# First edge pass: the extra one-hot is built straight from PSUM, and the source staging and spreading are rescheduled between VectorE and TensorE

A Trainium2 kernel in raw Bass, reviewed for correctness before it was run.

## The reference

~~~python
import numpy as np
import jax
import jax.numpy as jnp
def _softmax(x, axis=-1):
    return jax.nn.softmax(x, axis=axis)
def _gelu(x):
    return jax.nn.gelu(x, approximate=True)
def _silu(x):
    return jax.nn.silu(x)
def _sigmoid(x):
    return jax.nn.sigmoid(x)
def _layernorm(x, axis=-1, eps=1e-05):
    m = jnp.mean(x, axis=axis, keepdims=True)
    v = jnp.var(x, axis=axis, keepdims=True)
    return (x - m) / jnp.sqrt(v + eps)
def _scatter_add(tgt, idx, src, axis=0):
    return tgt.at[idx].add(src)
def _segment_sum(src, seg, n):
    return jax.ops.segment_sum(src, seg, n)
kernel_name = 'mk_gnn_preln_d2_gnn_r32_da268c'
def setup_inputs(seed: int=0):
    np.random.seed(seed)
    _w = jnp.asarray
    def _rec_inputs():
        import jax
        import jax.numpy as jnp
        _gk = jax.random.key(seed)
        x = -0.000202 + 1 * jax.random.normal(jax.random.fold_in(_gk, 1), (3125, 128), jnp.float32)
        _s = jax.random.randint(jax.random.fold_in(_gk, 2), (25000,), 0, 3125, jnp.int32)
        _d = jax.random.randint(jax.random.fold_in(_gk, 3), (25000,), 0, 3125, jnp.int32)
        _loop = jnp.arange(3125, dtype=jnp.int32)
        src = jnp.concatenate([_s, _d, _loop])
        dst = jnp.concatenate([_d, _s, _loop])
        _o = jnp.argsort(dst, stable=True)
        src = src[_o]
        dst = dst[_o]
        edge_attr_128 = -5.16925e-05 + 1.00005 * jax.random.normal(jax.random.fold_in(_gk, 13), (53125, 128), jnp.float32)
        return (x, src, dst, edge_attr_128)
    x, src, dst, edge_attr_128 = _rec_inputs()
    def _L0_gnn_setup():
        import jax
        import jax.numpy as jnp
        import numpy as np
        N_NODES = 50000
        N_EDGES = 50000
        D_IN = 128
        D_EDGE = 64
        D_NODE = 128
        key = jax.random.key(seed)
        ks = jax.random.split(key, 9)
        s = 0.05
        return {'node_features': jax.random.normal(ks[0], (N_NODES, D_IN), dtype=jnp.float32), 'W_fs': jax.random.normal(ks[1], (D_IN, D_EDGE), dtype=jnp.float32) * s, 'b_fs': jax.random.normal(ks[2], (D_EDGE,), dtype=jnp.float32) * s, 'W_gn': jax.random.normal(ks[3], (D_IN, D_NODE), dtype=jnp.float32) * s, 'b_gn': jax.random.normal(ks[4], (D_NODE,), dtype=jnp.float32) * s, 'W_gin': jax.random.normal(ks[5], (D_EDGE, D_NODE), dtype=jnp.float32) * s, 'b_gin': jax.random.normal(ks[6], (D_NODE,), dtype=jnp.float32) * s, 'senders': jax.random.randint(ks[7], (N_EDGES,), 0, N_NODES, dtype=jnp.int32), 'receivers': jax.random.randint(ks[8], (N_EDGES,), 0, N_NODES, dtype=jnp.int32)}
    _L0_gnn_all = _L0_gnn_setup()
    _L0_gnn_in = {k: v for k, v in _L0_gnn_all.items() if k in ('W_fs', 'b_fs', 'W_gn', 'b_gn', 'W_gin', 'b_gin')}
    del _L0_gnn_all
    def _L1_gnn_setup():
        import jax, jax.numpy as jnp
        import numpy as np
        N, E, B = (50000, 25000, 16)
        DX = DE = DU = DO = 128
        IN1 = 2 * DX + DE + DU
        IN2 = DX + DO + DU
        key = jax.random.key(seed)
        ks = jax.random.split(key, 9)
        x = jax.random.normal(ks[0], (N, DX), dtype=jnp.float32)
        edge_index = jax.random.randint(ks[1], (2, E), 0, N, dtype=jnp.int64)
        edge_attr = jax.random.normal(ks[2], (E, DE), dtype=jnp.float32)
        u = jax.random.normal(ks[3], (B, DU), dtype=jnp.float32)
        batch = jnp.sort(jax.random.randint(ks[4], (N,), 0, B, dtype=jnp.int64))
        W1 = jax.random.normal(ks[5], (DO, IN1), dtype=jnp.float32) / np.sqrt(IN1)
        b1 = jnp.zeros((DO,), dtype=jnp.float32)
        W2 = jax.random.normal(ks[6], (DO, IN2), dtype=jnp.float32) / np.sqrt(IN2)
        b2 = jnp.zeros((DO,), dtype=jnp.float32)
        return {'x': x, 'edge_index': edge_index, 'edge_attr': edge_attr, 'u': u, 'batch': batch, 'W1': W1, 'b1': b1, 'W2': W2, 'b2': b2}
    _L1_gnn_all = _L1_gnn_setup()
    _L1_gnn_in = {k: v for k, v in _L1_gnn_all.items() if k in ('u', 'W1', 'b1', 'W2', 'b2')}
    del _L1_gnn_all
    return {'x': x, 'src': src, 'dst': dst, 'edge_attr_128': edge_attr_128, 'L0_gnn_W_fs': _L0_gnn_in['W_fs'], 'L0_gnn_b_fs': _L0_gnn_in['b_fs'], 'L0_gnn_W_gn': _L0_gnn_in['W_gn'], 'L0_gnn_b_gn': _L0_gnn_in['b_gn'], 'L0_gnn_W_gin': _L0_gnn_in['W_gin'], 'L0_gnn_b_gin': _L0_gnn_in['b_gin'], 'L1_gnn_u': _L1_gnn_in['u'], 'L1_gnn_W1': _L1_gnn_in['W1'], 'L1_gnn_b1': _L1_gnn_in['b1'], 'L1_gnn_W2': _L1_gnn_in['W2'], 'L1_gnn_b2': _L1_gnn_in['b2']}
def reference(x, src, dst, edge_attr_128, L0_gnn_W_fs, L0_gnn_b_fs, L0_gnn_W_gn, L0_gnn_b_gn, L0_gnn_W_gin, L0_gnn_b_gin, L1_gnn_u, L1_gnn_W1, L1_gnn_b1, L1_gnn_W2, L1_gnn_b2):
    import jax
    import jax.numpy as jnp
    def _L0_gnn_ref(node_features, W_fs, b_fs, W_gn, b_gn, W_gin, b_gin, senders, receivers):
        import jax
        import jax.numpy as jnp
        import numpy as np
        N_NODES = 50000
        N_EDGES = 50000
        D_IN = 128
        D_EDGE = 64
        D_NODE = 128
        num_nodes = node_features.shape[0]
        proj = node_features @ W_fs + b_fs
        edges = jax.nn.relu(proj[senders])
        agg = jax.ops.segment_max(edges, receivers, num_segments=num_nodes)
        agg = jnp.where(jnp.isfinite(agg), agg, jnp.zeros((), dtype=agg.dtype))
        nodes = node_features @ W_gn + b_gn + (agg @ W_gin + b_gin)
        return nodes
    def _L1_gnn_ref(x, edge_index, edge_attr, u, batch, W1, b1, W2, b2):
        import jax, jax.numpy as jnp
        import numpy as np
        N, E, B = (50000, 25000, 16)
        DX = DE = DU = DO = 128
        IN1 = 2 * DX + DE + DU
        IN2 = DX + DO + DU
        col, row = (edge_index[0], edge_index[1])
        msg_in = jnp.concatenate([x[row], x[col], edge_attr, u[batch[row]]], axis=1)
        edge_messages = jax.nn.relu(msg_in @ W1.T + b1)
        aggregated = jax.ops.segment_sum(edge_messages, row, num_segments=x.shape[0])
        node_in = jnp.concatenate([x, aggregated, u[batch]], axis=1)
        return jax.nn.relu(node_in @ W2.T + b2)
    edge_index = jnp.stack([src, dst])
    batch0 = jnp.zeros((3125,), jnp.int32)
    h = jnp.maximum(_layernorm(x, axis=-1), 0.0)
    x = x + _L0_gnn_ref(h, L0_gnn_W_fs, L0_gnn_b_fs, L0_gnn_W_gn, L0_gnn_b_gn, L0_gnn_W_gin, L0_gnn_b_gin, src, dst)
    h = jnp.maximum(_layernorm(x, axis=-1), 0.0)
    x = x + _L1_gnn_ref(h, edge_index, edge_attr_128, L1_gnn_u, batch0, L1_gnn_W1, L1_gnn_b1, L1_gnn_W2, L1_gnn_b2)
    return x
_drawn_inputs = setup_inputs
def setup_inputs(seed=0):
    import zlib
    import numpy as np
    out = dict(_drawn_inputs(seed))
    spreads = {'L1_gnn_b1': (0.0, 0.1), 'L1_gnn_b2': (0.0, 0.391)}
    factors = {'L0_gnn_b_fs': 6.759}
    for name, (base, spread) in spreads.items():
        noise = np.random.default_rng([zlib.crc32(name.encode()), seed]).standard_normal(out[name].shape)
        drawn = base * np.exp(spread * noise) if base else spread * noise
        out[name] = jnp.asarray(drawn.astype(out[name].dtype))
    for name, factor in factors.items():
        out[name] = (out[name] * factor).astype(out[name].dtype)
    return out
~~~

## The kernel before

This version passed the check below.

Parts that the change does not touch are left out, as marked.

~~~python
import concourse.bass as bass
from concourse import mybir
from contextlib import ExitStack
N_NODES, N_EDGES, F, FE = 3125, 53125, 128, 64
P = 128
NT = -(-N_NODES // P)
NPAD = NT * P
TG = 4
GROUPS = [range(t, min(t + TG, NT)) for t in range(0, NT, TG)]
NG = len(GROUPS)
AHEAD = 2
LAG = 3
CH = 512
TPC = CH // P
RING = 4
RING2 = 8
NCH = -(-N_EDGES // (CH * RING2)) * RING2
EPAD = NCH * CH
HALF = EPAD // 2
NCH1 = NCH // 2
EC = EPAD // P
TPG = TPC - 1
NSPLIT = 3
QUARTERS = [range(NT * n // RING, NT * (n + 1) // RING) for n in range(RING)]
NHOT = NCH // RING - 1
HC = EC // NCH1
PAIR = 2
XTRA = NCH1 // RING - 1
XK = 1
XJ = TPG - 1
EPS = 1e-5
DST_PAD = NPAD
WARM_UP = (36, 24)
MID = 2048
SKIP = 1 << 17
def gnn_program(nc, x, src1, src_hot1, src2, src_hot2, dst, edge_t, w_fs, b_fs, w_gn, b_gn, w_gin, b_gin, u, w1_t, b1,
                w2_t, b2, out):
    fp32, bf16, i32, u8 = mybir.dt.float32, mybir.dt.bfloat16, mybir.dt.int32, mybir.dt.uint8
    fp16 = mybir.dt.float16
    ALU = mybir.AluOpType
    ACT = mybir.ActivationFunctionType
    with ExitStack() as ctx:
        def sb(name, shape, dt=fp32):
            return ctx.enter_context(nc.sbuf_tensor(name, shape, dt))
        def sem(name):
            return ctx.enter_context(nc.semaphore(name))
        def sems(name, n):
            return [sem(f"{name}{i}") for i in range(n)]
        p_tab = nc.dram_tensor("p_tab", (NPAD, FE), fp32).ap()
        b_tab = nc.dram_tensor("b_tab", (NPAD, F), fp32).ap()
        same_dram = nc.dram_tensor("same_dram", (1, EPAD), u8).ap()
        max_rows = nc.dram_tensor("max_rows", (HALF, 2 * FE), fp32).ap()
        seed_rows = nc.dram_tensor("seed_rows", (EPAD, F), fp32).ap()
        sum_rows = nc.dram_tensor("sum_rows", (EPAD, F), fp32).ap()
# ... lines 55 to 61 left out
        ident_bf = sb("ident_bf", [P, P], bf16)
        ident_h = sb("ident_h", [P, P], fp16)
        zeros_bf = sb("zeros_bf", [P, P], bf16)
        eps = sb("eps", [P, 1])
# ... lines 66 to 86 left out
        res = agg2_t[:, 1, :, :, :]
        node_wide = agg2_t[:, :, :, :, :].rearrange("p a k t e -> p (a k t e)").bitcast(fp16)[:, 0:NT * P]
        node_wide = node_wide.rearrange("p (t e) -> p t e", t=NT)
        agg2_t = agg2_t[:, 0, :, :, :]
# ... lines 91 to 104 left out
        same2 = sb("same2", [P, EPAD], u8)
        sizes = [2 * NT * NSPLIT * FE, 2 * 2 * NT * 2 * P, 4 * NT * FE, 2 * NT * P]
        ends = [sum(sizes[:n + 1]) for n in range(len(sizes))]
        parts, hot_src, rest, hot_x = (same2[:, e - n:e].bitcast(dt)
                                       for e, n, dt in zip(ends, sizes, (bf16, bf16, fp32, bf16)))
        hot_x = hot_x.rearrange("p (t e) -> p t e", t=NT)
        parts = parts.rearrange("p (t c) -> p t c", t=NT)
        hot_src = hot_src.rearrange("p (k t h e) -> p k t h e", k=2, t=NT, h=2)
        rest = rest.rearrange("p (t f) -> p t f", t=NT)
        src_i = sb("src_i", [P, NCH1, 2], i32)
        src_m = sb("src_m", [P, 2, 2], fp16)
        row_parts = sb("row_parts", [P, 2, NSPLIT, 2, FE], bf16)
        row_parts2 = row_parts[:, 0, :, :, :].rearrange("p s h f -> p s (h f)")
        src_x = sb("src_x", [P, XTRA], i32)
        src_mx = sb("src_mx", [P, 1], fp16)
        src_wx = sb("src_wx", [P, P], fp16)
        x_low = sb("x_low", [P, FE])
        src_i2 = sb("src_i2", [P, NHOT], i32)
        src_m2 = sb("src_m2", [P, 1], fp16)
        hot_lo = sb("hot_lo", [P, 2, HC // PAIR, P, PAIR], bf16)
        hot_hi = sb("hot_hi", [P, 2, HC // PAIR, NT, PAIR], bf16)
        ones = sb("ones", [P, P])
        upto = sb("upto", [P, NT])
        before = sb("before", [P, NT])
        seg_begin = sb("seg_begin", [P, NT])
        seg_end = sb("seg_end", [P, NT])
        seg_count = sb("seg_count", [P, NT])
        empty = sb("empty", [P, NT])
        filled = sb("filled", [P, NT])
        last_f = sb("last_f", [P, NT])
        upper = sb("upper", [P, NT])
# ... lines 136 to 141 left out
        mid_f = sb("mid_f", [P, 1])
        is_mid = sb("is_mid", [P, NT])
        pick = sb("pick", [P, RING2, 2 * TPC], i32)
        rows = sb("rows", [P, RING2, TPC, F])
        edges = sb("edges", [P, RING, CH])
        dst_now, dst_before, dst_hi_i, dst_lo_i = (edges[:, k, 0:EC].bitcast(i32) for k in range(RING))
        seeds = sb("seeds", [P, RING, TPC, F])
        zeros = seeds[:, 0:2, :, :].rearrange("p k r f -> p (k r f)")
        fill = sb("fill", [P, 2, CH])
        msg = sb("msg", [P, 2, CH])
        scan = sb("scan", [P, 2, CH])
        back = sb("back", [P, RING, CH])
        ps = [ctx.enter_context(nc.psum_tensor(f"ps{i}", [P, 2 * CH], fp32)) for i in range(4)]
        bank = [ps[i // 2][:, (i % 2) * CH:(i % 2 + 1) * CH] for i in range(8)]
        hist = bank[4][:, 0:NT]
        seg_ps = bank[4][:, P:P + 2 * NT]
        row_psx = bank[7][:, 0:NSPLIT * FE]
        src_psx = bank[6][:, P:P + P // 2].bitcast(fp16)
        bias_ps = bank[5][:, 0:2 * F]
        src_ps2 = bank[6][:, 0:P // 2].bitcast(fp16)
        row_ps2 = bank[7][:, 0:NSPLIT * F]
        row_ps = bank[5][:, 0:2 * NSPLIT * FE]
        src_ps = bank[6][:, 0:P].bitcast(fp16).rearrange("p (h e) -> p h e", h=2)
        x_loaded = sems("x_loaded", NG)
        w0_loaded = sem("w0_loaded")
        w12_loaded = sem("w12_loaded")
        dst_loaded = sem("dst_loaded")
        mid_loaded = sem("mid_loaded")
        s_pool = sem("s_pool")
        consts = sem("consts")
        dve_consts = sem("dve_consts")
# ... lines 173 to 198 left out
        p_stored = sem("p_stored")
        act_warm = sem("act_warm")
        node_m_ready = sem("node_m_ready")
        node_wide_ready = sem("node_wide_ready")
        idents_ready = sem("idents_ready")
        src_loaded = sem("src_loaded")
        hi_made = sem("hi_made")
        rest_made = sem("rest_made")
        mid_made = sem("mid_made")
        parts_ready = sem("parts_ready")
        staged = sem("staged")
        spread = sem("spread")
        hot_src_ready = sem("hot_src_ready")
        row_made = sem("row_made")
        staged_x = sem("staged_x")
        copied_x = sem("copied_x")
        hotx_ready = sem("hotx_ready")
        quarterx_done = sem("quarterx_done")
        x_half = sem("x_half")
        x_summed = sem("x_summed")
        row_split = sem("row_split")
        b_hi_made = sem("b_hi_made")
        b_rest_made = sem("b_rest_made")
        b_mid_made = sem("b_mid_made")
        b_parts_ready = sem("b_parts_ready")
        staged2 = sem("staged2")
        spread2 = sem("spread2")
        hot2_ready = sem("hot2_ready")
        quarter_done = sem("quarter_done")
        row2_split = sem("row2_split")
        zeroed = sem("zeroed")
# ... lines 230 to 275 left out
        def gathers1(k, n):
            return (2 * TPG - 1) * n + 1 if k == XK else 2 * TPG * n
        def gathers2(k):
            return (TPC - 1, int(k == 0)) if k % RING == 0 else (TPC, 0)
        @block.sync
        def _(sp):
            x_v = x.rearrange("(t p) f -> p t f", p=P)
            def load_row(to, row, done):
                sp.dma_start(to, row.unsqueeze(0).to_broadcast([P, to.shape[-1]])).then_inc(done, 16)
            for q, g in enumerate(GROUPS):
                sp.dma_start(xs[:, g.start:g.stop, :], x_v[:, g.start:g.stop, :]).then_inc(x_loaded[q], 16)
# ... lines 287 to 315 left out
            for q, g in enumerate(GROUPS):
                sp.wait_ge(p_relued, q + 1)
                sp.dma_start(p_v[:, g.start:g.stop, :], p_out[:, g.start:g.stop, :]).then_inc(p_stored, 16)
            sp.dma_start(mid_i[:, :], dst[0:1, HALF:HALF + 1].to_broadcast([P, 1])).then_inc(mid_loaded, 16)
            load_row(bias_g2[:, 0, :], b_gn, w12_loaded)
            load_row(bias_g2[:, 1, :], b_gin, w12_loaded)
# ... lines 322 to 339 left out
            for k in range(RING):
                sp.wait_ge(stored1[k], 16 * (NCH1 // RING))
            sp.dma_start(carry[:, :], max_rows[HALF - 1:HALF, 0:FE].to_broadcast([P, FE])).then_inc(carry_loaded, 16)
            b_v = b_tab.rearrange("(t p) f -> p t f", p=P)
            sp.wait_ge(row_made, NCH1)
            sp.wait_ge(quarterx_done, RING * XTRA)
            piece = EPAD // NG // P * P
            for q, g in enumerate(GROUPS):
                e0, e1 = q * piece, (q + 1) * piece if q + 1 < NG else EPAD
                sp.wait_ge(agg_got[q], 16 * len(g))
                sp.dma_start(same2[:, e0:e1], same_dram[0:1, e0:e1].to_broadcast([P, e1 - e0])).then_inc(same2_loaded, 16)
                sp.wait_ge(b_ready, q + 1)
                sp.dma_start(b_v[:, g.start:g.stop, :], ab[:, g.start:g.stop, F:2 * F]).then_inc(b_stored, 16)
# ... lines 353 to 478 left out
        def _(act):
# ... lines 480 to 484 left out
            def relu_ht(q, phase):
                n, g = phase * NG + q, GROUPS[q]
                act.wait_ge(ht_made, n + 1)
                nc.scalar.activation(ht[:, g.start:g.stop, :].rearrange("p t f -> p (t f)"),
                                     bank[n % 2][:, 0:len(g) * P], ACT.Relu).then_inc(ht_ready, 1)
            act.wait_ge(dve_consts, 1)
            nc.scalar.activation(std[:, 0:1], eps[:, 0:1], ACT.Sqrt).then_inc(act_warm, 1)
# ... lines 492 to 544 left out
            for q, g in enumerate(GROUPS):
# ... lines 546 to 549 left out
                nc.scalar.copy(ab[:, g.start:g.stop, F:2 * F],
                               bank[6][:, 0:len(g) * F].rearrange("p (t f) -> p t f", f=F)).then_inc(b_ready, 1)
                if q + AHEAD < NG:
                    norm_std(q + AHEAD, 1)
# ... lines 554 to 573 left out
            def finish2(i, k, last=False):
# ... lines 575 to 577 left out
                if not (isinstance(i, int) and i == 0 and k == 0):
                    store2(i if k else i - 1, (k - 1) % RING2)
            act.wait_ge(b_ready, NG)
            act.wait_ge(seeded, 16 * NT)
            for q, g in enumerate(GROUPS):
                nc.scalar.copy(b_parts[:, g.start:g.stop, 0:F], ab[:, g.start:g.stop, F:]).then_inc(b_hi_made, 1)
            for q, g in enumerate(GROUPS):
                act.wait_ge(b_rest_made, q + 1)
                nc.scalar.copy(b_parts[:, g.start:g.stop, F:2 * F], h[:, q % 2, 0:len(g), :]).then_inc(b_mid_made, 1)
            for k in range(RING2):
                finish2(0, k)
# ... lines 589 to 594 left out
            for q, g in enumerate(GROUPS):
                m = len(g)
                act.wait_ge(agg2_turned, q + 1)
                if q >= 2:
# ... lines 599 to 602 left out
        def _(dve):
# ... lines 604 to 606 left out
            dve.wait_ge(iota_ready, 1)
            nc.vector.tensor_scalar(node_m[:, :], node_i[:, :], MID, None, ALU.subtract).then_inc(node_m_ready, 1)
            def norm_stats(q, phase):
                n, g = phase * NG + q, GROUPS[q]
# ... lines 611 to 626 left out
            def make_p(q):
                g = GROUPS[q]
                m = len(g)
                dve.wait_ge(p_made, q + 1)
                nc.vector.tensor_tensor(p_out[:, g.start:g.stop, :],
                                        bank[2 + q % LAG][:, 0:m * FE].rearrange("p (t f) -> p t f", f=FE),
                                        bias_p[:, :].unsqueeze(1).to_broadcast([P, m, FE]), ALU.add).then_inc(p_pre, 1)
                dve.wait_ge(p_pre, q + 1)
                nc.vector.tensor_scalar_max(p_out[:, g.start:g.stop, :], p_out[:, g.start:g.stop, :], 0.0
# ... lines 636 to 659 left out
            nc.vector.tensor_copy(ident_h[:, :], ident[:, :]).then_inc(idents_ready, 1)
            def stage(i, k):
                g = RING * i + k
                if not (isinstance(i, int) and g < 2):
                    dve.wait_ge(spread, g - 1)
                nc.vector.tensor_scalar(src_m[:, k % 2, :], src_i[:, bass.ds(g, 1), :].rearrange("p o h -> p (o h)"),
                                        MID, None, ALU.subtract).then_inc(staged, 1)
            def hots(i, k):
                g = RING * i + k
                dve.wait_ge(spread, g + 1)
                if not (isinstance(i, int) and g < 2):
                    dve.wait_ge(row_made, g - 1)
                nc.vector.tensor_tensor(hot_src[:, k % 2, :, :, :],
                                        src_ps.unsqueeze(1).to_broadcast([P, NT, 2, P]),
                                        node_wide[:, :, :].unsqueeze(2).to_broadcast([P, NT, 2, P]), ALU.is_equal
                                        ).then_inc(hot_src_ready, 1)
            def stage_x(n):
                if not (isinstance(n, int) and n == 0):
                    dve.wait_ge(spread, RING * n - 2)
                nc.vector.tensor_scalar(src_mx[:, :], src_x[:, bass.ds(n, 1)], MID, None, ALU.subtract
                                        ).then_inc(staged_x, 1)
            def copy_x(n):
                dve.wait_ge(spread, RING * n + 2 if not (isinstance(n, int) and n == 0) else 1)
                if not (isinstance(n, int) and n == 0):
                    dve.wait_ge(hotx_ready, RING * n)
                nc.vector.tensor_copy(src_wx[:, :], src_psx).then_inc(copied_x, 1)
            def hots_x(n, k):
                g = QUARTERS[k]
                dve.wait_ge(copied_x, n + 1)
                if not (isinstance(n, int) and n == 0):
                    dve.wait_ge(quarterx_done, RING * (n - 1) + k + 1)
                nc.vector.tensor_tensor(hot_x[:, g.start:g.stop, :],
                                        src_wx[:, :].unsqueeze(1).to_broadcast([P, len(g), P]),
                                        node_wide[:, g.start:g.stop, :], ALU.is_equal).then_inc(hotx_ready, 1)
            def add_x(n):
                dve.wait_ge(quarterx_done, RING * (n + 1))
                nc.vector.tensor_copy(x_low[:, :], row_psx[:, 2 * FE:]).then_inc(x_half, 1)
                dve.wait_ge(x_half, 2 * n + 1)
                nc.vector.tensor_tensor(x_low[:, :], row_psx[:, FE:2 * FE], x_low[:, :], ALU.add).then_inc(x_half, 1)
                dve.wait_ge(x_half, 2 * n + 2)
                dve.wait_ge(rows_t, RING * n + XK + 1)
                nc.vector.tensor_tensor(rows[:, XK, XJ, FE:], row_psx[:, 0:FE], x_low[:, :], ALU.add
                                        ).then_inc(x_summed, 1)
            dve.wait_ge(src_loaded, 48)
            stage(0, 0)
            stage(0, 1)
            stage_x(0)
            dve.wait_ge(node_wide_ready, 1)
            hots(0, 0)
            copy_x(0)
            dve.wait_ge(hi_made, 1)
            nc.vector.tensor_tensor(rest[:, :, :], p_out[:, :, :], parts[:, :, 0:FE], ALU.subtract).then_inc(rest_made, 1)
            for q, g in enumerate(GROUPS):
                dve.wait_ge(g_made, q + 1)
                dve.wait_ge(h_ready, q + 1)
                nc.vector.tensor_tensor(xs[:, g.start:g.stop, :], xs[:, g.start:g.stop, :],
                                        bank[q % 2][:, 0:len(g) * F].rearrange("p (t f) -> p t f", f=F), ALU.add
                                        ).then_inc(x0_added, 1)
                if q == NG // 2:
                    dve.wait_ge(mid_made, 1)
                    nc.vector.tensor_tensor(parts[:, :, 2 * FE:], rest[:, :, :], parts[:, :, FE:2 * FE], ALU.subtract
                                            ).then_inc(parts_ready, 1)
            nc.vector.tensor_scalar(dst_hi_i[:, :], dst_now[:, :], 7, None, ALU.arith_shift_right)
            nc.vector.tensor_scalar(dst_lo_i[:, :], dst_now[:, :], P - 1, None, ALU.bitwise_and).then_inc(split_dst, 1)
            dve.wait_ge(split_dst, 1)
            nc.vector.tensor_copy(dst_hi[:, :], dst_hi_i[:, :])
            nc.vector.tensor_copy(dst_lo[:, :], dst_lo_i[:, :])
            dve.wait_ge(iota_ready, 1)
            nc.vector.tensor_copy(iota_bf[:, :, :], iota_i[:, :].unsqueeze(2).to_broadcast([P, P, PAIR]))
            nc.vector.tensor_copy(node_f[:, :], node_i[:, :])
            dve.wait_ge(mid_loaded, 16)
            nc.vector.tensor_copy(mid_f[:, :], mid_i[:, :]).then_inc(split_dst, 1)
            dve.wait_ge(split_dst, 2)
            nc.vector.tensor_scalar(is_mid[:, :], node_f[:, :], mid_f[:, 0:1], None, ALU.is_equal)
            dve.wait_ge(w12_loaded, 16 * 8)
            nc.vector.tensor_copy(u0_wide[:, :], u0[:, 0:1].to_broadcast([P, P])).then_inc(u0_ready, 1)
            nc.vector.tensor_tensor(bias_g[:, :], bias_g2[:, 0, :], bias_g2[:, 1, :], ALU.add).then_inc(bias_ready, 1)
            dve.wait_ge(bias_made, 1)
            nc.vector.tensor_tensor(bias_a[:, :], bias_ps[:, 0:F], bias_12[:, 0, :], ALU.add)
            nc.vector.tensor_tensor(bias_y[:, :], bias_ps[:, F:], bias_12[:, 1, :], ALU.add).then_inc(bias_ready, 1)
            def scan1(i, k):
                g = RING * i + k
                peeled = isinstance(i, int) and i == 0
                if not peeled or k >= 2:
                    dve.wait_ge(hist_added, g - 1)
                sets = HC // PAIR
                nc.vector.tensor_tensor(hot_hi[:, k % 2, :, :, :],
                                        dst_hi[:, bass.ds(HC * g, HC)].rearrange("p (s o c) -> p s o c", s=sets, o=1)
                                        .to_broadcast([P, sets, NT, PAIR]),
                                        iota_bf[:, 0:NT, :].unsqueeze(1).to_broadcast([P, sets, NT, PAIR]),
                                        ALU.is_equal)
                nc.vector.tensor_tensor(hot_lo[:, k % 2, :, :, :],
                                        dst_lo[:, bass.ds(HC * g, HC)].rearrange("p (s o c) -> p s o c", s=sets, o=1)
                                        .to_broadcast([P, sets, P, PAIR]),
                                        iota_bf[:, :, :].unsqueeze(1).to_broadcast([P, sets, P, PAIR]),
                                        ALU.is_equal).then_inc(hot_ready, 1)
                if not peeled or k > 0:
                    dve.wait_ge(scanned1, g)
                if not peeled or k >= 2:
                    dve.wait_ge(back1, g - 1)
                dve.wait_ge(rows_t, g + 1)
                nc.vector.tensor_tensor_scan(scan[:, k % 2, :], same1[:, bass.ds(CH * g, CH)], bank[k % 2],
                                             scan[:, (k + 1) % 2, CH - 1:CH], ALU.mult, ALU.max
                                             ).then_inc(scanned1, 1)
            dve.wait_ge(same1_loaded, 32)
            stage(0, 2)
            hots(0, 1)
            hots_x(0, 0)
            stage(0, 3)
            def work1(i, k, builds=True, ahead=True):
                scan1(i, k)
                if k == 0 and not (isinstance(i, int) and i == 0):
                    add_x(i - 1)
                if ahead or k + 2 < RING:
                    hots(i + (k + 2) // RING, (k + 2) % RING)
                if k == RING - 1 and builds and ahead:
                    copy_x(i + 1)
                if (builds and ahead) or (ahead and k + 1 < RING):
                    hots_x(i + (k + 1) // RING, (k + 1) % RING)
                if k == 1 and builds and ahead:
                    stage_x(i + 1)
                if ahead:
                    stage(i + 1, k)
            for k in range(RING):
                work1(0, k)
            with dve.Fori(1, NCH1 // RING - 2) as i:
                for k in range(RING):
                    work1(i, k)
            for k in range(RING):
                work1(NCH1 // RING - 2, k, builds=False)
            for k in range(RING):
                work1(NCH1 // RING - 1, k, builds=False, ahead=False)
            step = [0]
            def link(ins):
                step[0] += 1
                ins.then_inc(seg_step, 1)
                dve.wait_ge(seg_step, step[0])
            dve.wait_ge(hist_done, 1)
            link(nc.vector.tensor_copy(seg_count[:, :], hist))
            dve.wait_ge(seg_moved, 1)
            link(nc.vector.tensor_tensor_scan(upto[:, :], zeros_bf[:, 0:NT], seg_ps[:, NT:], 0.0, ALU.add, ALU.add))
            link(nc.vector.tensor_tensor(before[:, :], upto[:, :], seg_ps[:, NT:], ALU.subtract))
            link(nc.vector.tensor_tensor(seg_begin[:, :], before[:, :], seg_ps[:, 0:NT], ALU.add))
            link(nc.vector.tensor_tensor(seg_end[:, :], seg_begin[:, :], seg_count[:, :], ALU.add))
            nc.vector.tensor_scalar(empty[:, :], seg_count[:, :], 0.0, None, ALU.is_equal)
            nc.vector.tensor_scalar(filled[:, :], seg_count[:, :], 0.0, None, ALU.is_gt)
            link(nc.vector.tensor_scalar(last_f[:, :], seg_end[:, :], -1.0, 0.0, ALU.add, ALU.max))
            link(nc.vector.tensor_scalar(upper[:, :], last_f[:, :], float(HALF), float(1 - EPAD), ALU.is_ge, ALU.mult))
# ... lines 808 to 815 left out
            dve.wait_ge(carry_loaded, 16)
            link(nc.vector.tensor_tensor(carried[:, :, :], carry[:, :].unsqueeze(1).to_broadcast([P, NT, FE]),
                                         is_mid[:, :].unsqueeze(2).to_broadcast([P, NT, FE]), ALU.mult))
            dve.wait_ge(bias_ready, 2)
            dve.wait_ge(x0_added, NG)
            nc.vector.tensor_tensor(xs[:, :, :], xs[:, :, :], bias_g[:, :].unsqueeze(1).to_broadcast([P, NT, F]),
                                    ALU.add).then_inc(bias_ready, 1)
            nstep = [0]
# ... lines 824 to 827 left out
            def clean_agg1(q):
                g0, g1 = GROUPS[q].start, GROUPS[q].stop
                dve.wait_ge(agg_got[q], 16 * (g1 - g0))
                nlink(nc.vector.tensor_tensor(agg1[:, g0:g1, :], agg1[:, g0:g1, :],
                                              filled[:, g0:g1].unsqueeze(2).to_broadcast([P, g1 - g0, FE]), ALU.mult))
                nc.vector.tensor_tensor(agg1[:, g0:g1, :], agg1[:, g0:g1, :], carried[:, g0:g1, :], ALU.max
                                        ).then_inc(agg1_ready, 1)
# ... lines 835 to 857 left out
            for q in range(NG):
# ... lines 859 to 865 left out
                nc.vector.tensor_tensor(ab[:, g0:g1, 0:F], bank[5][:, 0:(g1 - g0) * F].rearrange("p (t f) -> p t f", f=F),
                                        bias_a[:, :].unsqueeze(1).to_broadcast([P, g1 - g0, F]), ALU.add
                                        ).then_inc(a_ready, 1)
                if q + AHEAD < NG:
                    norm(q + AHEAD)
            def fill2(i, k):
                c = RING2 * i + k
                peeled = isinstance(i, int) and i == 0
                dve.wait_ge(seeds_t, c + 1)
                if not peeled or k > 0:
                    dve.wait_ge(filled2, c)
                nc.vector.tensor_tensor_scan(fill[:, k % 2, :], same2[:, bass.ds(CH * c, CH)], bank[k % 2],
                                             fill[:, (k + 1) % 2, CH - 1:CH], ALU.mult, ALU.add
                                             ).then_inc(filled2, 1)
            def join2(i, k):
# ... lines 881 to 883 left out
                dve.wait_ge(filled2, c + 1)
                if not peeled or k >= 2:
                    dve.wait_ge(scanned2, c - 1)
                nc.vector.tensor_tensor(msg[:, k % 2, :], fill[:, k % 2, :], bank[2 + k % 2], ALU.add
# ... lines 888 to 904 left out
            def hots2(i, k):
# ... lines 906 to 909 left out
                nc.vector.tensor_tensor(hot_src2[:, g.start:g.stop, :],
                                        src_ps2.unsqueeze(1).to_broadcast([P, len(g), P]),
                                        node_wide[:, g.start:g.stop, :], ALU.is_equal).then_inc(hot2_ready, 1)
            def work2(i, k, last=False):
                fill2(i, k)
                if not (isinstance(i, int) and i == 0 and k == 0):
                    scan2(i if k else i - 1, (k - 1) % RING2)
                join2(i, k)
                if not (last and k + 2 >= RING):
# ... lines 919 to 949 left out
            def clean_agg2(q):
                g0, g1 = GROUPS[q].start, GROUPS[q].stop
                dve.wait_ge(agg_got[q], 32 * (g1 - g0))
                nc.vector.tensor_tensor(agg2[:, g0:g1, 0:F], agg2[:, g0:g1, 0:F],
                                        filled[:, g0:g1].unsqueeze(2).to_broadcast([P, g1 - g0, F]), ALU.mult
                                        ).then_inc(agg2_ready, 1)
            clean_agg2(0)
            for q in range(NG):
# ... lines 958 to 962 left out
                nc.vector.tensor_tensor(res[:, q % 2, 0:m, :],
                                        bank[q][:, 0:m * F].rearrange("p (t f) -> p t f", f=F),
                                        bias_y[:, :].unsqueeze(1).to_broadcast([P, m, F]), ALU.add).then_inc(out_pre, 1)
                dve.wait_ge(out_pre, q + 1)
                nc.vector.scalar_tensor_tensor(out=xs[:, g0:g1, :].rearrange("p t f -> p (t f)"),
# ... lines 968 to 971 left out
        def _(pe):
            def turn_h(q, phase):
                n = phase * NG + q
                pe.wait_ge(h_ready, n + 1)
                if n >= 2:
                    pe.wait_ge(ht_ready, n - 1)
                for j in range(len(GROUPS[q])):
                    last = nc.tensor.transpose(bank[n % 2][:, j * P:(j + 1) * P], h[:, n % 2, j, :], ident[:, :])
                last.then_inc(ht_made, 1)
# ... lines 981 to 990 left out
            pe.wait_ge(w0_loaded, 16 * 3)
            turn_h(0, 0)
            warm_up(WARM_UP[1])
            for q in range(NG):
                if q + 1 < NG:
                    turn_h(q + 1, 0)
                pe.wait_ge(ht_ready, q + 1)
                if q >= LAG:
                    pe.wait_ge(p_pre, q - LAG + 1)
                times(bank[2 + q % LAG], q, w0[:, 0:FE], p_made)
            def spread_src(i, k, x=None):
                g = RING * i + k
                pe.wait_ge(staged, g + 1)
                if not (isinstance(i, int) and g == 0):
                    pe.wait_ge(hot_src_ready, g)
                if k == 2 and not (isinstance(i, int) and i == XTRA):
                    pe.wait_ge(copied_x, i + 1)
                for half in range(2):
                    last = nc.tensor.transpose(src_ps[:, half, :],
                                               src_m[:, k % 2, half:half + 1].to_broadcast([P, P]), ident_h[:, :])
                if x is not None:
                    pe.wait_ge(staged_x, x + 1)
                    last = nc.tensor.transpose(src_psx, src_mx[:, 0:1].to_broadcast([P, P]), ident_h[:, :])
                last.then_inc(spread, 1)
            def quarter_x(n, k):
                pe.wait_ge(hotx_ready, RING * n + k + 1)
                if k == 0 and not (isinstance(n, int) and n == 0):
                    pe.wait_ge(x_summed, n)
                for t in QUARTERS[k]:
                    last = nc.tensor.matmul(row_psx, hot_x[:, t, :], parts[:, t, :], start=(t == 0), stop=(t == NT - 1))
                last.then_inc(quarterx_done, 1)
            pe.wait_ge(idents_ready, 1)
            spread_src(0, 0, x=0)
            for q in range(NG):
                if q >= 2:
# ... lines 1026 to 1042 left out
            def turn1(i, k, builds=True, ahead=True):
                g = RING * i + k
                peeled = isinstance(i, int) and i == 0
                pe.wait_ge(got1[k], 16 * gathers1(k, i + 1))
                if k == XK and not peeled:
                    pe.wait_ge(x_summed, i)
                if not peeled or k >= 2:
                    pe.wait_ge(scanned1, g - 1)
                for j in range(TPG):
                    nc.tensor.transpose(bank[k % 2][:, j * P:(j + 1) * P], rows[:, k, j, :], ident[:, :])
                pe.wait_ge(row_split, g + 1)
                for s in range(NSPLIT):
                    last = nc.tensor.matmul(bank[k % 2][:, TPG * P:], row_parts[:, k % 2, s, :, :].rearrange("p h f -> p (h f)"),
                                            ident_bf[:, :], start=(s == 0), stop=(s == NSPLIT - 1))
                last.then_inc(rows_t, 1)
                pe.wait_ge(hot_ready, g + 1)
                for j in range(HC):
                    last = nc.tensor.matmul(hist, hot_lo[:, k % 2, j // PAIR, :, j % PAIR],
                                            hot_hi[:, k % 2, j // PAIR, :, j % PAIR], start=False, stop=False)
                last.then_inc(hist_added, 1)
                if ahead or k + 1 < RING:
                    make_rows(i + (k + 1) // RING, (k + 1) % RING)
                if ahead:
                    quarter_x(i, k)
                if ahead or k + 3 < RING:
                    spread_src(i + (k + 3) // RING, (k + 3) % RING,
                               x=i + 1 if k == 2 and builds and ahead else None)
                pe.wait_ge(scanned1, g + 1)
                if not peeled or k >= 2:
                    pe.wait_ge(copied1, g - 1)
                for j in range(TPC):
                    last = nc.tensor.transpose(bank[2 + k % 2][:, j * P:(j + 1) * P], scan[:, k % 2, j::TPC],
                                               ident[:, :])
                last.then_inc(back1, 1)
            pe.wait_ge(x0_added, NG)
            pe.wait_ge(parts_ready, 1)
            pe.wait_ge(bias_ready, 2)
            pe.wait_ge(copied_x, 1)
            spread_src(0, 1)
            make_rows(0, 0)
            spread_src(0, 2)
            for k in range(RING):
                turn1(0, k)
            with pe.Fori(1, NCH1 // RING - 2) as i:
                for k in range(RING):
                    turn1(i, k)
            for k in range(RING):
                turn1(NCH1 // RING - 2, k, builds=False)
            for k in range(RING):
                turn1(NCH1 // RING - 1, k, builds=False, ahead=False)
            nc.tensor.matmul(hist, zeros_bf[:, :], zeros_bf[:, 0:NT], start=False, stop=True).then_inc(hist_done, 1)
            pe.wait_ge(seg_step, 1)
            nc.tensor.matmul(seg_ps[:, 0:NT], below[:, :], seg_count[:, :], start=True, stop=True)
            nc.tensor.matmul(seg_ps[:, NT:], ones[:, :], seg_count[:, :], start=True, stop=True).then_inc(seg_moved, 1)
            pe.wait_ge(copied1, NCH1)
            pe.wait_ge(bias_ready, 2)
# ... lines 1099 to 1105 left out
            def gin(q):
                pe.wait_ge(agg1_t_ready, q + 1)
                if q > 0:
                    pe.wait_ge(x1_ready, q)
                for j in range(len(GROUPS[q])):
                    last = nc.tensor.matmul(bank[3][:, j * F:(j + 1) * F], agg1_t[:, q % 2, j, :], wgin[:, :],
                                            start=True, stop=True)
# ... lines 1113 to 1131 left out
            def front2(i, k):
# ... lines 1133 to 1135 left out
                pe.wait_ge(seeds_loaded[k4], 32 * i + 16 * (k // RING) + 16)
                if not peeled or k >= 2:
                    pe.wait_ge(filled2, c - 1)
                for j in range(TPC):
                    last = nc.tensor.transpose(bank[k % 2][:, j::TPC], seeds[:, k4, j, :], ident[:, :])
                last.then_inc(seeds_t, 1)
                pe.wait_ge(edges_loaded[k4], 32 * i + 16 * (k // RING) + 16)
                if not peeled or k >= 2:
                    pe.wait_ge(pre_ready, c - 1)
                nc.tensor.matmul(bank[2 + k % 2], w1[:, 2, :], edges[:, k4, :], start=True, stop=False)
                each, more = gathers2(k)
                pe.wait_ge(got2[k], 16 * (each * (i + 1) + more))
                for j in range(TPG if hot else TPC):
                    last = nc.tensor.matmul(bank[2 + k % 2][:, j * P:(j + 1) * P], rows[:, k, j, :], ident[:, :],
                                            start=False, stop=(j == TPC - 1))
# ... lines 1151 to 1156 left out
            def back_2(i, k):
                c = RING2 * i + k
                peeled = isinstance(i, int) and i == 0
                pe.wait_ge(scanned2, c + 1)
                if not peeled or k >= 2:
                    pe.wait_ge(copied2, c - 1)
                for j in range(TPC):
# ... lines 1164 to 1166 left out
            def spread2_src(n):
                pe.wait_ge(staged2, n + 1)
                if not (isinstance(n, int) and n == 0):
                    pe.wait_ge(hot2_ready, RING * n)
                nc.tensor.transpose(src_ps2, src_m2[:, 0:1].to_broadcast([P, P]), ident_h[:, :]).then_inc(spread2, 1)
            def quarter2(i, k):
                c = RING2 * i + k
# ... lines 1174 to 1218 left out
def kernel(x, src, dst, edge_attr_128, L0_gnn_W_fs, L0_gnn_b_fs, L0_gnn_W_gn, L0_gnn_b_gn, L0_gnn_W_gin,
# ... lines 1220 to 1240 left out
    ins = [nc.dram_tensor(name, a.shape, mybir.dt.from_np(a.dtype), kind="ExternalInput").ap()
           for name, a in arrays.items()]
    out = nc.dram_tensor("out", (N_NODES, F), mybir.dt.float32, kind="ExternalOutput").ap()
# ... lines 1244 to 1247 left out
~~~

## The change

The change removes the copy of the extra source row from PSUM into `src_wx`, so `hots_x` compares `src_psx` with `node_wide` directly and one VectorE instruction per four chunks disappears. Bank 6 is now read by both `hots` and `hots_x`, so `spread_src` waits on `hotx_ready` before it writes that bank. The spread moves to just after `rows_t` in `turn1` and runs two chunks ahead instead of three. `stage`, `stage_x` and the prologue are shifted to match. `seg_ps` also moves to a different column offset in bank 4.

~~~diff
--- before.py
+++ after.py
@@ -116,9 +116,8 @@
         row_parts = sb("row_parts", [P, 2, NSPLIT, 2, FE], bf16)
         row_parts2 = row_parts[:, 0, :, :, :].rearrange("p s h f -> p s (h f)")
         src_x = sb("src_x", [P, XTRA], i32)
         src_mx = sb("src_mx", [P, 1], fp16)
-        src_wx = sb("src_wx", [P, P], fp16)
         x_low = sb("x_low", [P, FE])
         src_i2 = sb("src_i2", [P, NHOT], i32)
         src_m2 = sb("src_m2", [P, 1], fp16)
         hot_lo = sb("hot_lo", [P, 2, HC // PAIR, P, PAIR], bf16)
@@ -153,9 +152,9 @@
         back = sb("back", [P, RING, CH])
         ps = [ctx.enter_context(nc.psum_tensor(f"ps{i}", [P, 2 * CH], fp32)) for i in range(4)]
         bank = [ps[i // 2][:, (i % 2) * CH:(i % 2 + 1) * CH] for i in range(8)]
         hist = bank[4][:, 0:NT]
-        seg_ps = bank[4][:, P:P + 2 * NT]
+        seg_ps = bank[4][:, 2 * P:2 * P + 2 * NT]
         row_psx = bank[7][:, 0:NSPLIT * FE]
         src_psx = bank[6][:, P:P + P // 2].bitcast(fp16)
         bias_ps = bank[5][:, 0:2 * F]
         src_ps2 = bank[6][:, 0:P // 2].bitcast(fp16)
@@ -210,9 +209,8 @@
         spread = sem("spread")
         hot_src_ready = sem("hot_src_ready")
         row_made = sem("row_made")
         staged_x = sem("staged_x")
-        copied_x = sem("copied_x")
         hotx_ready = sem("hotx_ready")
         quarterx_done = sem("quarterx_done")
         x_half = sem("x_half")
         x_summed = sem("x_summed")
@@ -674,23 +672,18 @@
                                         node_wide[:, :, :].unsqueeze(2).to_broadcast([P, NT, 2, P]), ALU.is_equal
                                         ).then_inc(hot_src_ready, 1)
             def stage_x(n):
                 if not (isinstance(n, int) and n == 0):
-                    dve.wait_ge(spread, RING * n - 2)
+                    dve.wait_ge(spread, RING * n - 2 if not (isinstance(n, int) and n == 1) else 1)
                 nc.vector.tensor_scalar(src_mx[:, :], src_x[:, bass.ds(n, 1)], MID, None, ALU.subtract
                                         ).then_inc(staged_x, 1)
-            def copy_x(n):
-                dve.wait_ge(spread, RING * n + 2 if not (isinstance(n, int) and n == 0) else 1)
-                if not (isinstance(n, int) and n == 0):
-                    dve.wait_ge(hotx_ready, RING * n)
-                nc.vector.tensor_copy(src_wx[:, :], src_psx).then_inc(copied_x, 1)
             def hots_x(n, k):
                 g = QUARTERS[k]
-                dve.wait_ge(copied_x, n + 1)
+                dve.wait_ge(spread, RING * n + 2 if not (isinstance(n, int) and n == 0) else 1)
                 if not (isinstance(n, int) and n == 0):
                     dve.wait_ge(quarterx_done, RING * (n - 1) + k + 1)
                 nc.vector.tensor_tensor(hot_x[:, g.start:g.stop, :],
-                                        src_wx[:, :].unsqueeze(1).to_broadcast([P, len(g), P]),
+                                        src_psx.unsqueeze(1).to_broadcast([P, len(g), P]),
                                         node_wide[:, g.start:g.stop, :], ALU.is_equal).then_inc(hotx_ready, 1)
             def add_x(n):
                 dve.wait_ge(quarterx_done, RING * (n + 1))
                 nc.vector.tensor_copy(x_low[:, :], row_psx[:, 2 * FE:]).then_inc(x_half, 1)
@@ -705,9 +698,8 @@
             stage(0, 1)
             stage_x(0)
             dve.wait_ge(node_wide_ready, 1)
             hots(0, 0)
-            copy_x(0)
             dve.wait_ge(hi_made, 1)
             nc.vector.tensor_tensor(rest[:, :, :], p_out[:, :, :], parts[:, :, 0:FE], ALU.subtract).then_inc(rest_made, 1)
             for q, g in enumerate(GROUPS):
                 dve.wait_ge(g_made, q + 1)
@@ -761,26 +753,23 @@
                 nc.vector.tensor_tensor_scan(scan[:, k % 2, :], same1[:, bass.ds(CH * g, CH)], bank[k % 2],
                                              scan[:, (k + 1) % 2, CH - 1:CH], ALU.mult, ALU.max
                                              ).then_inc(scanned1, 1)
             dve.wait_ge(same1_loaded, 32)
+            hots_x(0, 0)
+            hots(0, 1)
             stage(0, 2)
-            hots(0, 1)
-            hots_x(0, 0)
-            stage(0, 3)
             def work1(i, k, builds=True, ahead=True):
                 scan1(i, k)
                 if k == 0 and not (isinstance(i, int) and i == 0):
                     add_x(i - 1)
                 if ahead or k + 2 < RING:
                     hots(i + (k + 2) // RING, (k + 2) % RING)
-                if k == RING - 1 and builds and ahead:
-                    copy_x(i + 1)
                 if (builds and ahead) or (ahead and k + 1 < RING):
                     hots_x(i + (k + 1) // RING, (k + 1) % RING)
                 if k == 1 and builds and ahead:
                     stage_x(i + 1)
-                if ahead:
-                    stage(i + 1, k)
+                if ahead or k + 3 < RING:
+                    stage(i + (k + 3) // RING, (k + 3) % RING)
             for k in range(RING):
                 work1(0, k)
             with dve.Fori(1, NCH1 // RING - 2) as i:
                 for k in range(RING):
@@ -1002,10 +991,12 @@
                 g = RING * i + k
                 pe.wait_ge(staged, g + 1)
                 if not (isinstance(i, int) and g == 0):
                     pe.wait_ge(hot_src_ready, g)
-                if k == 2 and not (isinstance(i, int) and i == XTRA):
-                    pe.wait_ge(copied_x, i + 1)
+                if isinstance(i, int) and i >= XTRA:
+                    pe.wait_ge(hotx_ready, RING * XTRA)
+                elif not (isinstance(i, int) and g == 0):
+                    pe.wait_ge(hotx_ready, g - 1 if not (isinstance(i, int) and g == 1) else 1)
                 for half in range(2):
                     last = nc.tensor.transpose(src_ps[:, half, :],
                                                src_m[:, k % 2, half:half + 1].to_broadcast([P, P]), ident_h[:, :])
                 if x is not None:
@@ -1054,8 +1045,11 @@
                 for s in range(NSPLIT):
                     last = nc.tensor.matmul(bank[k % 2][:, TPG * P:], row_parts[:, k % 2, s, :, :].rearrange("p h f -> p (h f)"),
                                             ident_bf[:, :], start=(s == 0), stop=(s == NSPLIT - 1))
                 last.then_inc(rows_t, 1)
+                if ahead or k + 2 < RING:
+                    spread_src(i + (k + 2) // RING, (k + 2) % RING,
+                               x=i + 1 if k == RING - 1 and builds and ahead else None)
                 pe.wait_ge(hot_ready, g + 1)
                 for j in range(HC):
                     last = nc.tensor.matmul(hist, hot_lo[:, k % 2, j // PAIR, :, j % PAIR],
                                             hot_hi[:, k % 2, j // PAIR, :, j % PAIR], start=False, stop=False)
@@ -1063,11 +1057,8 @@
                 if ahead or k + 1 < RING:
                     make_rows(i + (k + 1) // RING, (k + 1) % RING)
                 if ahead:
                     quarter_x(i, k)
-                if ahead or k + 3 < RING:
-                    spread_src(i + (k + 3) // RING, (k + 3) % RING,
-                               x=i + 1 if k == 2 and builds and ahead else None)
                 pe.wait_ge(scanned1, g + 1)
                 if not peeled or k >= 2:
                     pe.wait_ge(copied1, g - 1)
                 for j in range(TPC):
@@ -1076,12 +1067,10 @@
                 last.then_inc(back1, 1)
             pe.wait_ge(x0_added, NG)
             pe.wait_ge(parts_ready, 1)
             pe.wait_ge(bias_ready, 2)
-            pe.wait_ge(copied_x, 1)
             spread_src(0, 1)
             make_rows(0, 0)
-            spread_src(0, 2)
             for k in range(RING):
                 turn1(0, k)
             with pe.Fori(1, NCH1 // RING - 2) as i:
                 for k in range(RING):
~~~

## The check

The check is the build for the chip, then a run in the instruction-level simulator with its race detector on. The run must end, and the outputs must be finite and agree with the reference within bounds. The ways it can end:

A. it passes
B. a data race: two accesses to the same memory (SBUF, PSUM or DRAM) that nothing orders, a PSUM bank conflict among them
C. a semaphore race: a wait that different increments can meet, or an increment or clear that is not ordered with a wait and can change what the wait sees
D. deadlock or hang: instructions wait on each other for ever, whether the build finds the cycle, the simulator stops, or the run times out
E. NaN or inf turns up in an output or on the way
F. wrong values: finite, but they differ from the reference by more than the check allows
G. a read of memory that was never written or still holds another tile's data, or an access out of bounds
H. the build refuses the kernel: no space, an operand or instruction that the hardware rules do not allow, or a check of the builder such as low-precision accumulation
I. the chip stops the program with an error

## The review, before the run

Constants: `NCH` = 104, `NCH1` = 52, `XTRA` = 12, `HC` = 8. The first pass covers i = 0 (peeled), 1..10 (`Fori`), 11 (`builds=False`) and 12 (`ahead=False`). Below, g = 4i + k.

**Bank 6, the main hazard.** TensorE writes `src_ps` and `src_psx`. VectorE reads them in `hots` and now in every `hots_x`. The Trainium skill's PSUM page says that two engines in one bank and quadrant at once is an error, even at different columns, so each spread must be fenced from both readers.

VectorE order in the steady state of `work1` at g is scan(g), hots(g+2), hots_x number g+1, stage(g+3). TensorE order in `turn1` is rows_t(g), spread(g+2), hist, make_rows(g+1), quarter_x(g), back.

spread(g) waits for `hot_src_ready` ≥ g and `hotx_ready` ≥ g−1, so hots(g−1) and hots_x number g−2 are done. The next VectorE read of bank 6 is hots(g), held by `dve.wait_ge(spread, g + 1)`. The bank is exclusive. At g = 1 the special value 1 matches the prologue, where `hots_x(0, 0)` precedes `hots(0, 1)`.

**src_psx lifetime.** `x=n` is spread with g = 4n+1, after `hotx_ready` ≥ 4n, so all four reads of n−1 are done. `hots_x` waits for `spread` ≥ 4n+2, which is that spread. Safe.

**src_mx.** `stage_x(n)` waits for 4n−2, the count after the spread of n−1; n = 1 uses 1, since x=0 rides on g = 0. Safe.

**src_m.** stage(g) waits for `spread` ≥ g−1, so the earlier reader of its slot is done. There are 3 prologue stages, then 4 per trip for i = 0..11, then one: 52. Safe.

**hot_x, row_psx, x_low.** The waits on `quarterx_done` and `x_summed` are unchanged and still fit the order.

**Steady-state progress.** spread(g+2) in turn g needs hots(g+1), hots_x number g and stage(g+2). All are in VectorE's work g−1, which needs only rows_t(g−1), spread(g+1) and older work. No cycle.

**The tail.** For i ≥ `XTRA` the code uses `pe.wait_ge(hotx_ready, RING * XTRA)`, a flat 48. There are 48 `hots_x` in all: 1 in the prologue, 4 at i = 0, 40 in the loop and 3 at i = 11. The total is reachable, but when it is reached matters:

- g = 49, 50 and 51 can use 48. By the general rule g = 49 needs exactly 48, and the last two are capped there.
- g = 48 needs only 47 by the general rule, but `spread_src(12, 0)` has i = 12 and takes the 48 branch.

`spread_src(12, 0)` is issued in `turn1(11, 2)`. The 48th `hots_x` is `hots_x(11, 3)`, issued in `work1(11, 2, builds=False)`. That same call issues `hots(12, 0)` first, and it executes `dve.wait_ge(spread, 49)`.

The 49th increment of `spread` comes from `spread_src(12, 0)` itself. TensorE waits with `hotx_ready` at 47 for 48. VectorE waits with `spread` at 48 for 49, one instruction ahead of the increment TensorE needs. Both streams are in order and no other shown code increments either semaphore. This is a closed cycle.

**Other checks.** `hots_x` has one PSUM input, in the same fp16 form that `hots` already uses. `seg_ps` occupies columns 256..305 of bank 4, clear of `hist`. In the visible code no use of `src_wx` or `copied_x` remains. Numerics are unchanged, since the same values are compared.

Least trust: the `i >= XTRA` branch of `spread_src`, at g = 48.

A 3%, B 3%, C 1%, D 90%, E 0.5%, F 1%, G 0.5%, H 1%, I 0%.

Forecast: D.

## The result

The version deadlocked.

~~~text
DeadlockException: Deadlock detected!
simulate(): machine quiescent with 25 timeline(s) still parked — deadlock:
  core 0 I-1256: parked on SemWait { wait: SyncWait { sync_type: semaphore, id: 153, ant_name: Some("row_made"), wait_mode: sem_ge_reg, wait_value: None, wait_reg: Some("Activation_tmp_1253") }, receive_overhead_ns: 4 }
  core 0 I-175: parked on SemWait { wait: SyncWait { sync_type: semaphore, id: 186, ant_name: Some("stored1_0"), wait_mode: sem_ge_imm, wait_value: Some(208), wait_reg: None }, receive_overhead_ns: 0 }
  core 0 I-2166: parked on SemWait { wait: SyncWait { sync_type: semaphore, id: 151, ant_name: Some("spread"), wait_mode: sem_ge_imm, wait_value: Some(49), wait_reg: None }, receive_overhead_ns: 11 }
  core 0 I-4131: parked on DeviceAcquire { device: Engine { engine: PE, component: WAIT_STAGE }, role: OTHER, parts: DeviceParts { mask: 65535, mode: 0 } }
  core 0 I-4131: parked on SemWait { wait: SyncWait { sync_type: semaphore, id: 155, ant_name: Some("hotx_ready"), wait_mode: sem_ge_imm, wait_value: Some(48), wait_reg: None }, receive_overhead_ns: 29 }
  core 0 I-4132: parked on DeviceAcquire { device: Engine { engine: PE, component: WAIT_STAGE }, role: OTHER, parts: DeviceParts { mask: 65535, mode: 0 } }
  core 0 I-4134: parked on DeviceAcquire { device: Engine { engine: PE, component: WAIT_STAGE }, role: OTHER, parts: DeviceParts { mask: 65535, mode: 0 } }
  core 0 I-4135: parked on DeviceAcquire { device: Engine { engine: PE, component: WAIT_STAGE }, role: OTHER, parts: DeviceParts { mask: 65535, mode: 0 } }
  core 0 I-4136: parked on DeviceAcquire { device: Engine { engine: PE, component: WAIT_STAGE }, role: OTHER, parts: DeviceParts { mask: 65535, mode: 0 } }
  core 0 I-4137: parked on DeviceAcquire { device: Engine { engine: PE, component: WAIT_STAGE }, role: OTHER, parts: DeviceParts { mask: 65535, mode: 0 } }
  core 0 I-4138: parked on DeviceAcquire { device: Engine { engine: PE, component: WAIT_STAGE }, role: OTHER, parts: DeviceParts { mask: 65535, mode: 0 } }
  core 0 I-4139: parked on DeviceAcquire { device: Engine { engine: PE, component: WAIT_STAGE }, role: OTHER, parts: DeviceParts { mask: 65535, mode: 0 } }
  core 0 I-612: parked on SemWait { wait: SyncWait { sync_type: semaphore, id: 179, ant_name: Some("rows_t"), wait_mode: sem_ge_reg, wait_value: None, wait_reg: Some("Pool_tmp_543") }, receive_overhead_ns: 8 }
  Core 0: DVE waits for PE, PE waits for DVE.
  The program has branches, so an instruction said to be still to come may never run.
  C
~~~

## The repair

A later version passed the same check. Against the failing version:

~~~diff
--- before.py
+++ after.py
@@ -986,22 +986,22 @@
                 pe.wait_ge(ht_ready, q + 1)
                 if q >= LAG:
                     pe.wait_ge(p_pre, q - LAG + 1)
                 times(bank[2 + q % LAG], q, w0[:, 0:FE], p_made)
             def spread_src(i, k, x=None):
                 g = RING * i + k
                 pe.wait_ge(staged, g + 1)
                 if not (isinstance(i, int) and g == 0):
                     pe.wait_ge(hot_src_ready, g)
-                if isinstance(i, int) and i >= XTRA:
-                    pe.wait_ge(hotx_ready, RING * XTRA)
-                elif not (isinstance(i, int) and g == 0):
-                    pe.wait_ge(hotx_ready, g - 1 if not (isinstance(i, int) and g == 1) else 1)
+                if not isinstance(i, int):
+                    pe.wait_ge(hotx_ready, g - 1)
+                elif g > 0:
+                    pe.wait_ge(hotx_ready, min(max(g - 1, 1), RING * XTRA))
                 for half in range(2):
                     last = nc.tensor.transpose(src_ps[:, half, :],
                                                src_m[:, k % 2, half:half + 1].to_broadcast([P, P]), ident_h[:, :])
                 if x is not None:
                     pe.wait_ge(staged_x, x + 1)
                     last = nc.tensor.transpose(src_psx, src_mx[:, 0:1].to_broadcast([P, P]), ident_h[:, :])
                 last.then_inc(spread, 1)
             def quarter_x(n, k):
                 pe.wait_ge(hotx_ready, RING * n + k + 1)
~~~

## Why

**The fault.** It lies in the new branch of `spread_src`:

`if isinstance(i, int) and i >= XTRA:`
`pe.wait_ge(hotx_ready, RING * XTRA)`

`RING * XTRA` is 48, the number of `hots_x` calls in the whole first pass. The branch makes every spread from chunk 48 on wait for all of them. For chunk 48 that total comes too late in VectorE's program to be waited for.

**TensorE's order.** `turn1` now issues the spread two chunks ahead, so `spread_src(12, 0)`, chunk 48, stands in `turn1(11, 2)`, after `last.then_inc(rows_t, 1)`. The 48 spreads of chunks 0 to 47 come earlier in the stream, so `spread` stands at 48. Only the end of this call raises it to 49.

**VectorE's order.** `work1(11, 2, builds=False)` first runs `scan1`. Its `dve.wait_ge(rows_t, g + 1)`, with g = 46, is met because TensorE has already issued that increment. Next comes `hots(12, 0)`, whose `dve.wait_ge(spread, g + 1)` asks for 49. Only after it, in the same call, comes `hots_x(11, 3)`.

The `hots_x` count is 1 in the prologue, 4 at i = 0, 40 over the loop's trips 1 to 10, and 2 in `work1(11, 0)` and `work1(11, 1)`. That makes 47, so `hots_x(11, 3)` is the 48th.

**The cycle.** VectorE stands at `hots(12, 0)` and needs the increment from `spread_src(12, 0)`. TensorE stands at the wait inside `spread_src(12, 0)` and needs the increment from `hots_x(11, 3)`, which VectorE reaches only after `hots(12, 0)`.

The message shows both sides: I-2166 parked on `spread` with `wait_value: Some(49)`, and I-4131 parked on `hotx_ready` with `wait_value: Some(48)`. It also says "DVE waits for PE, PE waits for DVE."

`quarter_x(11, 3)` also waits for `hotx_ready` at 48. It stands in `turn1(11, 3)`, after `spread_src(12, 0)`, so TensorE cannot have reached it. On VectorE, `stage(12, 2)` also asks for `spread` at 49, but it follows `hots_x(11, 3)`.

**The repair.** The line that cures it is `pe.wait_ge(hotx_ready, min(max(g - 1, 1), RING * XTRA))`. Chunk 48 now waits for 47, which `hots_x(11, 2)` reaches in `work1(11, 1)`. The values elsewhere are as before:

- chunk 1: 1;
- chunks 2 to 47: g − 1;
- chunk 49: 48;
- chunks 50 and 51: capped at 48;
- chunk 0: no wait.

The `if not isinstance(i, int):` branch keeps g − 1 for the loop, and `elif g > 0:` keeps the exemption of chunk 0. These two lines only rearrange the cases.

This is a cure. When chunk 48's spread writes bank 6, `hot_src_ready` ≥ 48 has closed `hots(11, 3)` and `hotx_ready` ≥ 47 has closed `hots_x(11, 2)`. VectorE's next read of the bank is `hots(12, 0)`, which waits for that spread, and the 48th `hots_x` comes behind it. That spread passes no `x`, so `src_psx` keeps the row that `hots_x(11, 3)` still needs. The fence therefore stays complete, and the repaired version passed the same check.

**Not settled.** The waits parked on `row_made` and `rows_t` hold register values that the message does not print. They and `stored1_0` at 208 fit engines starved behind the two. The edits to `seg_ps` and `stage_x` take no part in the cycle. The removal of `src_wx` enters it only as the reason why the spread waits on `hotx_ready` at all. The repair leaves all three alone.

## On a chip

A chip would very likely hang here too, because both streams reach these waits in order and neither count can ever arrive. This rests on the code and on the Trainium skill's "Debugging Trainium Hangs", which gives unsatisfiable semaphore waits as a cause of kernel hangs; no chip run is shown.

## The review in hindsight

The review was right in both letter and cause. What decided it was asking of the flat 48 not only whether it is reached but when: "The total is reachable, but when it is reached matters". It then set the two in-order streams side by side for chunk 48, with `spread_src(12, 0)` in `turn1(11, 2)` against `hots(12, 0)` ahead of `hots_x(11, 3)` in `work1(11, 2, builds=False)`. The two values it predicted, 48 for `hotx_ready` and 49 for `spread`, are the ones in the tool's message. Its remark that chunk 48 "needs only 47 by the general rule" is the value the repair uses.

There is one small flaw of presentation: "hots_x number g+1" counts from zero, while "the 48th `hots_x`" counts from one. A reader must convert between the two, but no conclusion depends on it.

## What to carry to other kernels

When a wait's running threshold is replaced by a fixed total in a peeled tail, check the first chunk that takes the new branch, not only that the total is reached in the end. Find the instruction that makes the last increment, list what stands before it in its own engine's stream, and see whether any of that waits for the instruction being fenced. Where producers stop early, capping the running value with `min`, as the repair here did, leaves the threshold unchanged below the cap; check that the cap is the number of increments really made.
